# A change to a kernel

A Trainium2 kernel in raw Bass. Each change is traced through the code before it is run; then its result is given, and at the end why.

## The inputs

From the reference program:

~~~python
kernel_name = 'mk_conv_preact_d1_conv_nchw384_6276e6'
_drawn_inputs = setup_inputs
def setup_inputs(seed: int = 0):
    np.random.seed(seed)
    _w = jnp.asarray
    def _rec_inputs():
        import jax
        import jax.numpy as jnp
        _gk = jax.random.key(seed)
        x = -0.0001476 + 0.9999 * jax.random.normal(jax.random.fold_in(_gk, 1), (32, 384, 56, 56), jnp.float32)
        return x
    x = _rec_inputs()
    def _L0_conv_setup():
        import jax, jax.numpy as jnp
        import numpy as np
        C = 384
        def dwconv(x, w, pad_h, pad_w, stride=(1, 1)):
            return jax.lax.conv_general_dilated(x, w, window_strides=stride, padding=((pad_h, pad_h), (pad_w, pad_w)), dimension_numbers=('NCHW', 'OIHW', 'NCHW'), feature_group_count=C)
        key = jax.random.key(seed)
        ks = jax.random.split(key, 12)
        f = lambda k, shape: jax.random.normal(k, shape, dtype=jnp.float32) * 0.05
        return {'x': jax.random.normal(ks[0], (32, C, 56, 56), dtype=jnp.float32), 'w77': f(ks[1], (C, 1, 7, 7)), 'b77': f(ks[2], (C,)), 'w53': f(ks[3], (C, 1, 5, 3)), 'b53': f(ks[4], (C,)), 'w35': f(ks[5], (C, 1, 3, 5)), 'b35': f(ks[6], (C,)), 'w7w': f(ks[7], (C, 1, 1, 7)), 'w7h': f(ks[8], (C, 1, 7, 1)), 'w5w': f(ks[9], (C, 1, 1, 5)), 'w5h': f(ks[10], (C, 1, 5, 1))}
    _L0_conv_all = _L0_conv_setup()
    _L0_conv_in = {k: v for k, v in _L0_conv_all.items() if k in ('w77', 'b77', 'w53', 'b53', 'w35', 'b35', 'w7w', 'w7h', 'w5w', 'w5h', )}
    del _L0_conv_all
    return {
        "x": x,
        "L0_conv_w77": _L0_conv_in["w77"],
        "L0_conv_b77": _L0_conv_in["b77"],
        "L0_conv_w53": _L0_conv_in["w53"],
        "L0_conv_b53": _L0_conv_in["b53"],
        "L0_conv_w35": _L0_conv_in["w35"],
        "L0_conv_b35": _L0_conv_in["b35"],
        "L0_conv_w7w": _L0_conv_in["w7w"],
        "L0_conv_w7h": _L0_conv_in["w7h"],
        "L0_conv_w5w": _L0_conv_in["w5w"],
        "L0_conv_w5h": _L0_conv_in["w5h"],
    }
def setup_inputs(seed=0):
    import zlib
    import numpy as np
    out = dict(_drawn_inputs(seed))
    spreads = {}
    factors = {'L0_conv_w7w': 3.654, 'L0_conv_w7h': 3.761, 'L0_conv_w5w': 4.756, 'L0_conv_w5h': 4.898}
    for name, (base, spread) in spreads.items():
        noise = np.random.default_rng([zlib.crc32(name.encode()), seed]).standard_normal(out[name].shape)
        drawn = base * np.exp(spread * noise) if base else spread * noise
        out[name] = jnp.asarray(drawn.astype(out[name].dtype))
    for name, factor in factors.items():
        out[name] = (out[name] * factor).astype(out[name].dtype)
    return out
~~~

## The kernel

This version passes the check below.

~~~python
import concourse.bass as bass
from concourse import mybir
from contextlib import ExitStack
def kernel_body(nc: bass.Bass, x, w77, b77, w53, b53, w35, b35, w7w, w7h, w5w, w5h, out):
    fp32 = mybir.dt.float32
    fp16 = mybir.dt.float16
    ALU = mybir.AluOpType
    ACT = mybir.ActivationFunctionType
    AX = mybir.AxisListType
    B, C, H, W = x.shape
    P = 128
    GROUPS = 32
    CG = C // GROUPS
    Q = P // B
    ROWS = H // Q
    PIX = ROWS * W
    PAD = 3
    TAPS = 2 * PAD + 1
    IR = ROWS + 2 * PAD
    HALO = PAD * W
    SLOT = IR * W
    TW = 6
    NT = -(-W // TW)
    KP = IR * TW
    ZP = NT * KP
    REST = W - (NT - 1) * TW
    OW = TW + 2 * PAD
    BAND = IR * OW
    SPLIT = 29
    HALVES = ((SPLIT, W), (0, SPLIT))
    BANK = 512
    CB = C // P
    CHUNK = 4
    NCH = CG // CHUNK
    XRING = 3
    AHEAD = XRING * NCH - 1
    STAT = 392
    PER = PIX // STAT
    NSTAT = CG * PER
    LATE = 2
    N_EARLY = NSTAT - (LATE + 1) * PER
    SHARE_AT = 3
    FETCH_AT = 4
    VAR_AT = 6
    ROOT_AT = 6
    SCALE_AT = 7
    PAD_AT = (7, 8, 9)
    N_STAT_STEPS = 7
    EPS = 1e-5
    XSCALE = 256.0
    KSCALE = 16384.0
    taps_strip = nc.dram_tensor("taps_strip", [C * 2 * BAND + BAND], fp16, kind="Internal").ap()
    chan_dram = nc.dram_tensor("chan_dram", [2, C], fp32, kind="Internal").ap()
    stats_dram = nc.dram_tensor("stats_dram", [P, 3], fp32, kind="Internal").ap()
    ctx = ExitStack()
    with ctx:
        def sb(name, shape, dt):
            return ctx.enter_context(nc.sbuf_tensor(name, shape, dt))
        def sem(name):
            return ctx.enter_context(nc.semaphore(name))
        with ExitStack() as early:
            def sb_early(name, shape, dt):
                return early.enter_context(nc.sbuf_tensor(name, shape, dt))
            k77 = sb_early("k77", [P, CB, TAPS, TAPS], fp32)
            k53 = sb_early("k53", [P, CB, 5, 3], fp32)
            k35 = sb_early("k35", [P, CB, 3, 5], fp32)
            k7w = sb_early("k7w", [P, CB, 7], fp32)
            k7h = sb_early("k7h", [P, CB, 7], fp32)
            k5w = sb_early("k5w", [P, CB, 5], fp32)
            k5h = sb_early("k5h", [P, CB, 5], fp32)
            bia = sb_early("bia", [P, 3, CB], fp32)
            outer7 = sb_early("outer7", [P, CB, 7, 7], fp32)
            outer5 = sb_early("outer5", [P, CB, 5, 5], fp32)
            kabs = sb_early("kabs", [P, CB, TAPS * TAPS], fp32)
            kmax = sb_early("kmax", [P, CB], fp32)
            krec = sb_early("krec", [P, CB], fp32)
            chcol = sb_early("chcol", [P, 2, CB], fp32)
            strip = sb_early("strip", [P, CB, 2, BAND], fp16)
        y = sb("y", [P, 2, PIX], fp32)
        xin = sb("xin", [P, XRING, CG, SLOT], fp32)
        z = sb("z", [P, 2, ZP], fp32)
        xT = sb("xT", [P, 3, 2, NT * P], fp16)
        band = sb("band", [P, CG, 2, BAND], fp16)
        chan = sb("chan", [P, 2, C], fp32)
        norm = sb("norm", [P, XRING, 4], fp32)
        bns = sb("bns", [P, NSTAT, 6], fp32)
        triple = sb("triple", [P, 3], fp32)
        quad = sb("quad", [P, Q, 3], fp32)
        mv = sb("mv", [P, 2], fp32)
        tmp = sb("tmp", [P, 4], fp32)
        root = sb("root", [P, 1], fp32)
        warm = sb("warm", [P, 2], fp32)
        pace = sb("pace", [P, 1], fp32)
        outside = sb("outside", [P, 2], fp32)
        inside = sb("inside", [P, 2], fp32)
        ident = sb("ident", [P, P], fp32)
        tail = sb("tail", [1, BAND], fp16)
        tps = ctx.enter_context(nc.psum_tensor("tps", [P, 2, 3 * BANK], fp32))
        cps = ctx.enter_context(nc.psum_tensor("cps", [P, 2, BANK], fp32))
        weights_loaded = sem("weights_loaded")
        strip_zeroed = sem("strip_zeroed")
        ident_zeroed = sem("ident_zeroed")
        ident_ready = sem("ident_ready")
        setup_step = sem("setup_step")
        strip_ready = sem("strip_ready")
        chcol_ready = sem("chcol_ready")
        strip_saved = sem("strip_saved")
        chan_saved = sem("chan_saved")
        chan_loaded = sem("chan_loaded")
        x_loaded = [[sem(f"x_loaded{j}_{k}") for k in range(NCH)] for j in range(XRING)]
        x_stored = [sem(f"x_stored{k}") for k in range(NCH)]
        band_loaded = [sem(f"band_loaded{k}") for k in range(NCH)]
        xin_zeroed = sem("xin_zeroed")
        z_zeroed = sem("z_zeroed")
        warm_set = sem("warm_set")
        outside_ready = sem("outside_ready")
        triple_ready = sem("triple_ready")
        triple_saved = sem("triple_saved")
        quad_loaded = sem("quad_loaded")
        stat_step = sem("stat_step")
        var_ready = sem("var_ready")
        root_ready = sem("root_ready")
        norm_ready = sem("norm_ready")
        pad_ready = sem("pad_ready")
        z_ready = sem("z_ready")
        rest_ready = sem("rest_ready")
        transposed = sem("transposed")
        hi_ready = sem("hi_ready")
        lo_ready = sem("lo_ready")
        half_done = [sem(f"half_done{h}") for h in range(2)]
        y_ready = [sem(f"y_ready{h}") for h in range(2)]
        sum_done = sem("sum_done")
        def wait(eng, semaphore, value):
            if not (type(value) is int and value <= 0):
                eng.wait_ge(semaphore, value)
        def last_group(g):
            return type(g) is int and g == GROUPS - 1
        def later(g, j, i, d):
            g2, j2, i2 = g + (i + d) // CG, j + (i + d) // CG, (i + d) % CG
            return g2, j2, i2, not (type(g2) is int and g2 >= GROUPS)
        def x_rows(q):
            top = max(0, q * ROWS - PAD)
            return top, min(H, (q + 1) * ROWS + PAD) - top
        def y_half(n_slot, h):
            c0, c1 = HALVES[h]
            return y[:, n_slot, :].rearrange("p (r w) -> p r w", w=W)[:, :, c0:c1]
        def c_half(h):
            c0, c1 = HALVES[h]
            return cps[:, h, 0:ROWS * (c1 - c0)].rearrange("p (r w) -> p r w", w=c1 - c0)
        LOOPS = (GROUPS - 1 - XRING) // XRING
        TAIL0 = 1 + LOOPS * XRING
        def all_groups(eng, steps):
            steps(0, 0)
            with eng.Fori(0, LOOPS) as it:
                for jj in range(XRING):
                    steps(it * XRING + (1 + jj), 1 + jj)
            for g in range(TAIL0, GROUPS):
                steps(g, g)
        block = ctx.enter_context(nc.Block())
        @block.sync
        def _(sp):
            small = [(k77[:, :, :, :], w77, 49), (k53[:, :, :, :], w53, 15), (k35[:, :, :, :], w35, 15),
                     (k7w[:, :, :], w7w, 7), (k7h[:, :, :], w7h, 7), (k5w[:, :, :], w5w, 5), (k5h[:, :, :], w5h, 5),
                     (bia[:, 0, :], b77, 1), (bia[:, 1, :], b53, 1), (bia[:, 2, :], b35, 1)]
            def load(g, slot, k):
                for q in range(Q):
                    top, rows = x_rows(q)
                    at = (top - (q * ROWS - PAD)) * W
                    src = bass.AP(x.tensor, (g * CG + k * CHUNK) * H * W + top * W,
                                  [[C * H * W, B], [H * W, CHUNK], [1, rows * W]])
                    sp.dma_start(xin[q::Q, slot, k * CHUNK:(k + 1) * CHUNK, at:at + rows * W],
                                 src).then_inc(x_loaded[slot][k], 16)
            def store(g, slot, k):
                for q in range(Q):
                    dst = bass.AP(out.tensor, (g * CG + k * CHUNK) * H * W + q * PIX,
                                  [[C * H * W, B], [H * W, CHUNK], [1, PIX]])
                    sp.dma_start(dst, xin[q::Q, slot, k * CHUNK:(k + 1) * CHUNK, HALO:HALO + PIX]).then_inc(x_stored[k], 16)
            def load_band(g, k):
                n = CHUNK * 2 * BAND
                dst = band[0:KP, k * CHUNK:(k + 1) * CHUNK, :, :].rearrange("p c a n -> p (c a n)")
                sp.dma_start(dst, bass.AP(taps_strip.tensor, (g * CG + k * CHUNK) * 2 * BAND,
                                          [[OW, IR], [1, TW], [1, n]])).then_inc(band_loaded[k], 16)
            sp.wait_ge(xin_zeroed, 1)
            for k in range(NCH):
                load(0, 0, k)
                if k == 0:
                    for dst, src, n in small:
                        sp.dma_start(dst, bass.AP(src.tensor, 0, [[CB * n, P], [1, CB * n]])).then_inc(weights_loaded, 16)
            sp.wait_ge(xin_zeroed, 2)
            load(1, 1, 0)
            sp.wait_ge(strip_ready, 1)
            sp.wait_ge(strip_zeroed, 1)
            sp.dma_start(bass.AP(taps_strip.tensor, 0, [[CB * 2 * BAND, P], [1, CB * 2 * BAND]]),
                         strip[:, :, :, :]).then_inc(strip_saved, 16)
            sp.dma_start(bass.AP(taps_strip.tensor, C * 2 * BAND, [[BAND, 1], [1, BAND]]),
                         tail[:, :]).then_inc(strip_saved, 16)
            sp.wait_ge(chcol_ready, 1)
            sp.dma_start(bass.AP(chan_dram.tensor, 0, [[CB, P], [C, 2], [1, CB]]), chcol[:, :, :]).then_inc(chan_saved, 16)
            sp.wait_ge(strip_saved, 32)
            load_band(0, 0)
            sp.wait_ge(chan_saved, 16)
            sp.dma_start(chan[:, :, :], bass.AP(chan_dram.tensor, 0, [[0, P], [1, 2 * C]])).then_inc(chan_loaded, 16)
            load_band(0, 1)
            load_band(0, 2)
            for e in range(NCH + 1, AHEAD):
                load(e // NCH, e // NCH, e % NCH)
            def steps(g, j):
                for k in range(NCH):
                    ahead = k + AHEAD
                    g2, k2 = g + ahead // NCH, ahead % NCH
                    if not last_group(g):
                        wait(sp, half_done[1], g * CG + (k + 1) * CHUNK)
                        load_band(g + 1, k)
                    if not (type(g2) is int and g2 >= GROUPS):
                        before = g if k else g - 1
                        wait(sp, x_stored[(k - 1) % NCH], (before + 1) * (16 * Q))
                        load(g2, (j + ahead // NCH) % XRING, k2)
                    wait(sp, sum_done, g * CG + (k + 1) * CHUNK)
                    store(g, j % XRING, k)
            all_groups(sp, steps)
            for k in range(NCH):
                sp.wait_ge(x_stored[k], GROUPS * (16 * Q))
        @block.gpsimd
        def _(pool):
            for j in range(XRING):
                nc.gpsimd.memset(xin[:, j, :, 0:HALO], 0.0)
                last = nc.gpsimd.memset(xin[:, j, :, HALO + PIX:SLOT], 0.0)
                if j == 0:
                    last.then_inc(xin_zeroed, 1)
                    nc.gpsimd.memset(ident[:, :], 0.0).then_inc(ident_zeroed, 1)
            last.then_inc(xin_zeroed, 1)
            nc.gpsimd.memset(tail[:, :], 0.0)
            nc.gpsimd.memset(strip[:, :, :, :], 0.0).then_inc(strip_zeroed, 1)
            pool.wait_ge(ident_zeroed, 1)
            nc.gpsimd.affine_select(out=ident[:, :], in_=ident[:, :], compare_op=ALU.not_equal, fill=1.0,
                                    base=0, pattern=[[-1, P]], channel_multiplier=1).then_inc(ident_ready, 1)
            nc.gpsimd.memset(z[:, :, :], 0.0).then_inc(z_zeroed, 1)
            def pads(g, j, k):
                for side, at in ((0, 0), (1, HALO + PIX)):
                    rows = xin[:, j % XRING, k * CHUNK:(k + 1) * CHUNK, at:at + HALO]
                    last = nc.gpsimd.tensor_scalar(rows, rows, inside[:, side:side + 1],
                                                   norm[:, j % XRING, 2 + side:3 + side], ALU.mult, ALU.add)
                last.then_inc(pad_ready, 1)
            def normalise_rest(g, j, i):
                cols = z[:, i % 2, :]
                cols = bass.AP(cols.tensor, cols.offset + (NT - 1) * KP + (IR - 1) * TW + REST - 1,
                               [cols.ap[0], [-TW, IR], [-1, REST]])
                nc.gpsimd.tensor_scalar(cols, xin[:, j % XRING, i, :].rearrange("p (r w) -> p r w", w=W)[:, :, 0:REST],
                                        norm[:, j % XRING, 0:1], norm[:, j % XRING, 1:2], ALU.mult, ALU.add).then_inc(rest_ready, 1)
            pool.wait_ge(outside_ready, 1)
            pool.wait_ge(norm_ready, 1)
            for k in range(NCH):
                pads(0, 0, k)
            pool.wait_ge(pad_ready, NCH)
            pool.wait_ge(z_zeroed, 1)
            for i in range(4):
                if i >= 2:
                    pool.wait_ge(transposed, i - 1)
                normalise_rest(0, 0, i)
            def steps(g, j):
                for i in range(CG):
                    n = g * CG + i
                    g2, j2, i2, there = later(g, j, i, 4)
                    if there:
                        pool.wait_ge(pad_ready, g2 * NCH + (i2 // CHUNK + 1))
                        pool.wait_ge(transposed, n + 3)
                    padded = i in PAD_AT and not last_group(g)
                    if padded:
                        pool.wait_ge(norm_ready, g + 2)
                    for h in range(2):
                        pool.wait_ge(y_ready[h], n + 1)
                    xs = xin[:, j % XRING, i, HALO:HALO + PIX]
                    nc.gpsimd.tensor_tensor(xs, xs, y[:, i % 2, :], ALU.add).then_inc(sum_done, 1)
                    if there:
                        normalise_rest(g2, j2, i2)
                    if padded:
                        pads(g + 1, j + 1, PAD_AT.index(i))
            all_groups(pool, steps)
        @block.scalar
        def _(act):
            def share_triples(g):
                act.wait_ge(triple_ready, g + 1)
                act.dma_start(bass.AP(stats_dram.tensor, 0, [[3, P], [1, 3]]), triple[:, :]).then_inc(triple_saved, 16)
            def fetch_quads(g):
                act.wait_ge(triple_saved, (g + 1) * 16)
                act.dma_start(quad[:, :, :].rearrange("p q v -> p (q v)"),
                              bass.AP(stats_dram.tensor, 0, [[3 * Q, B], [0, Q], [1, 3 * Q]])).then_inc(quad_loaded, 16)
            def standard_deviation(g):
                act.wait_ge(var_ready, g + 1)
                nc.scalar.activation(root[:, :], tmp[:, 0:1], ACT.Sqrt).then_inc(root_ready, 1)
            def normalise(g, j, i):
                n = g * CG + i
                act.wait_ge(pad_ready, g * NCH + (i // CHUNK + 1))
                wait(act, transposed, n - 1)
                tiles = z[:, i % 2, :]
                tiles = bass.AP(tiles.tensor, tiles.offset + (NT - 1) * KP - 1, [tiles.ap[0], [-KP, NT - 1], [-TW, IR], [-1, TW]])
                rows = xin[:, j % XRING, i, :].rearrange("p (r w) -> p r w", w=W)[:, :, REST:W]
                nc.scalar.activation(tiles, rows.rearrange("p r (t c) -> p t r c", c=TW), ACT.Identity,
                                     bias=norm[:, j % XRING, 1:2], scale=norm[:, j % XRING, 0:1]).then_inc(z_ready, 1)
            def high(g, i):
                n = g * CG + i
                act.wait_ge(transposed, n + 1)
                wait(act, half_done[1], n - 2)
                nc.scalar.activation(xT[0:KP, i % 3, 0, :], tps[0:KP, i % 2, 0:NT * P], ACT.Copy).then_inc(hi_ready, 1)
            def second_half(g, i):
                n = g * CG + i
                act.wait_ge(half_done[1], n + 1)
                wait(act, sum_done, n - 1)
                nc.scalar.activation(y_half(i % 2, 1), c_half(1), ACT.Identity, bias=chan[:, 1, bass.ds(n, 1)],
                                     scale=chan[:, 0, bass.ds(n, 1)]).then_inc(y_ready[1], 1)
            act.wait_ge(warm_set, 1)
            nc.scalar.activation(warm[:, 1:2], warm[:, 0:1], ACT.Sqrt)
            share_triples(0)
            fetch_quads(0)
            standard_deviation(0)
            act.wait_ge(z_zeroed, 1)
            normalise(0, 0, 0)
            normalise(0, 0, 1)
            for i in range(3):
                high(0, i)
                if i < 2:
                    normalise(0, 0, i + 2)
            act.wait_ge(chan_loaded, 16)
            def steps(g, j):
                late = 1 if type(g) is int and g == 0 else 0
                for i in range(CG):
                    second_half(g, i)
                    g2, j2, i2, there = later(g, j, i, 3)
                    if there:
                        high(g2, i2)
                    g2, j2, i2, there = later(g, j, i, 4)
                    if there:
                        normalise(g2, j2, i2)
                    if not last_group(g):
                        if i - late == SHARE_AT:
                            share_triples(g + 1)
                        if i - late == FETCH_AT:
                            fetch_quads(g + 1)
                        if i - late == ROOT_AT:
                            standard_deviation(g + 1)
            all_groups(act, steps)
        @block.vector
        def _(dve):
            done = [0]
            def link(ins):
                done[0] += 1
                ins.then_inc(setup_step, 1)
                dve.wait_ge(setup_step, done[0])
            nc.vector.memset(warm[:, 0:1], 1.0).then_inc(warm_set, 1)
            link(nc.vector.memset(triple[:, 0:1], 1.0))
            dve.wait_ge(ident_ready, 1)
            quarters = ident[:, :].rearrange("p (b q) -> p q b", q=Q)
            nc.vector.tensor_reduce(outside[:, 0:1], quarters[:, 0, :], AX.X, ALU.add)
            link(nc.vector.tensor_reduce(outside[:, 1:2], quarters[:, Q - 1, :], AX.X, ALU.add))
            nc.vector.tensor_scalar(inside[:, :], outside[:, :], -1.0, 1.0, ALU.mult, ALU.add).then_inc(outside_ready, 1)
            def statistics(g, j, s):
                i, part = s // PER, s % PER
                if s == 0:
                    wait(dve, triple_ready, g)
                if s % (CHUNK * PER) == 0:
                    if type(g) is int:
                        count = g // XRING + 1
                    else:
                        count = loads_in_loop(j)
                    dve.wait_ge(x_loaded[j % XRING][i // CHUNK], count * (16 * Q))
                at = HALO + part * STAT
                return nc.vector.bn_stats(bns[:, s, :], xin[:, j % XRING, i, at:at + STAT])
            trip = [None]
            def loads_in_loop(j):
                return trip[0] + (j // XRING + 1)
            def aggregate(g):
                dve.wait_ge(stat_step, g * N_STAT_STEPS + 1)
                nc.vector.memset(pace[:, :], 0.0)
                nc.vector.bn_aggr(triple[:, 1:3], bns[:, :, :].rearrange("p s v -> p (s v)")).then_inc(triple_ready, 1)
            ve, r0, u = tmp[:, 0:1], tmp[:, 1:2], tmp[:, 2:3]
            def variance(g, j):
                dve.wait_ge(quad_loaded, (g + 1) * 16)
                nc.vector.memset(pace[:, :], 0.0)
                nc.vector.bn_aggr(mv[:, :], quad[:, :, :].rearrange("p q v -> p (q v)")).then_inc(stat_step, 1)
                dve.wait_ge(stat_step, g * N_STAT_STEPS + 2)
                nc.vector.tensor_scalar(ve, mv[:, 1:2], EPS, None, ALU.add).then_inc(var_ready, 1)
                nc.vector.tensor_scalar(norm[:, j % XRING, 2:4], outside[:, :], mv[:, 0:1], None, ALU.mult).then_inc(stat_step, 1)
            def scale_and_shift(g, j):
                step = g * N_STAT_STEPS + 2
                nrm = norm[:, j % XRING, :]
                dve.wait_ge(root_ready, g + 1)
                nc.vector.reciprocal(r0, root[:, :]).then_inc(stat_step, 1)
                dve.wait_ge(stat_step, step + 2)
                nc.vector.scalar_tensor_tensor(out=u, in0=r0, scalar=ve, in1=r0, op0=ALU.mult, op1=ALU.mult).then_inc(stat_step, 1)
                dve.wait_ge(stat_step, step + 3)
                nc.vector.tensor_scalar(u, u, -0.5 * XSCALE, 1.5 * XSCALE, ALU.mult, ALU.add).then_inc(stat_step, 1)
                dve.wait_ge(stat_step, step + 4)
                nc.vector.tensor_tensor(nrm[:, 0:1], r0, u, ALU.mult).then_inc(stat_step, 1)
                dve.wait_ge(stat_step, step + 5)
                nc.vector.scalar_tensor_tensor(out=nrm[:, 1:2], in0=mv[:, 0:1], scalar=-1.0, in1=nrm[:, 0:1],
                                               op0=ALU.mult, op1=ALU.mult).then_inc(norm_ready, 1)
            def low(g, i):
                n = g * CG + i
                dve.wait_ge(hi_ready, n + 1)
                nc.vector.tensor_tensor(xT[0:KP, i % 3, 1, :], tps[0:KP, i % 2, 0:NT * P], xT[0:KP, i % 3, 0, :],
                                        ALU.subtract).then_inc(lo_ready, 1)
            def first_half(g, i):
                n = g * CG + i
                dve.wait_ge(half_done[0], n + 1)
                wait(dve, sum_done, n - 1)
                nc.vector.tensor_scalar(y_half(i % 2, 0), c_half(0), chan[:, 0, bass.ds(n, 1)], chan[:, 1, bass.ds(n, 1)],
                                        ALU.mult, ALU.add).then_inc(y_ready[0], 1)
            for s in range(CHUNK * PER):
                statistics(0, 0, s)
            dve.wait_ge(weights_loaded, 160)
            nc.vector.tensor_tensor(outer7[:, :, :, :], k7h[:, :, :].unsqueeze(3).to_broadcast([P, CB, 7, 7]),
                                    k7w[:, :, :].unsqueeze(2).to_broadcast([P, CB, 7, 7]), ALU.mult)
            link(nc.vector.tensor_tensor(outer5[:, :, :, :], k5h[:, :, :].unsqueeze(3).to_broadcast([P, CB, 5, 5]),
                                         k5w[:, :, :].unsqueeze(2).to_broadcast([P, CB, 5, 5]), ALU.mult))
            link(nc.vector.tensor_tensor(k77[:, :, 1:6, 2:5], k77[:, :, 1:6, 2:5], k53[:, :, :, :], ALU.add))
            link(nc.vector.tensor_tensor(k77[:, :, 2:5, 1:6], k77[:, :, 2:5, 1:6], k35[:, :, :, :], ALU.add))
            link(nc.vector.tensor_tensor(k77[:, :, :, :], k77[:, :, :, :], outer7[:, :, :, :], ALU.add))
            link(nc.vector.tensor_tensor(k77[:, :, 1:6, 1:6], k77[:, :, 1:6, 1:6], outer5[:, :, :, :], ALU.add))
            flat = k77[:, :, :, :].rearrange("p c a b -> p c (a b)")
            link(nc.vector.scalar_tensor_tensor(out=kabs[:, :, :], in0=flat, scalar=-1.0, in1=flat, op0=ALU.mult, op1=ALU.max))
            link(nc.vector.tensor_reduce(kmax[:, :], kabs[:, :, :], AX.X, ALU.max))
            link(nc.vector.tensor_scalar(kmax[:, :], kmax[:, :], 1e-30, None, ALU.max))
            link(nc.vector.reciprocal(krec[:, :], kmax[:, :]))
            link(nc.vector.tensor_scalar(krec[:, :], krec[:, :], KSCALE, None, ALU.mult))
            link(nc.vector.tensor_tensor(kabs[:, :, :], flat, krec[:, :].unsqueeze(2).to_broadcast([P, CB, 49]), ALU.mult))
            dve.wait_ge(strip_zeroed, 1)
            hi, lo = [strip[:, :, part, :].rearrange("p c (a b) -> p c a b", b=OW)[:, :, IR - TAPS:, OW - TAPS:]
                      for part in range(2)]
            scaled = kabs[:, :, :].rearrange("p c (a b) -> p c a b", b=TAPS)
            link(nc.vector.tensor_copy(hi, scaled))
            nc.vector.tensor_tensor(lo, scaled, hi, ALU.subtract).then_inc(strip_ready, 1)
            nc.vector.tensor_scalar(chcol[:, 0, :], kmax[:, :], 1.0 / (KSCALE * XSCALE), None, ALU.mult)
            link(nc.vector.tensor_tensor(bia[:, 0, :], bia[:, 0, :], bia[:, 1, :], ALU.add))
            nc.vector.tensor_tensor(chcol[:, 1, :], bia[:, 0, :], bia[:, 2, :], ALU.add).then_inc(chcol_ready, 1)
            for s in range(CHUNK * PER, NSTAT):
                last = statistics(0, 0, s)
            last.then_inc(stat_step, 1)
            aggregate(0)
            variance(0, 0)
            scale_and_shift(0, 0)
            for s in range(CHUNK * PER):
                statistics(1, 1, s)
            low(0, 0)
            low(0, 1)
            dve.wait_ge(chan_loaded, 16)
            def steps(g, j):
                first = type(g) is int and g == 0
                late = 1 if first else 0
                more = [not (type(g) is int and g + d >= GROUPS) for d in range(3)]
                if first:
                    pieces = [(1, s) for s in range(CHUNK * PER, NSTAT)] + [(2, s) for s in range(N_EARLY)]
                    a, b = NSTAT - CHUNK * PER, LATE + late + 1
                    upto = [a * (i + 1) // b if i < b else a + N_EARLY * max(0, i - 5) // (CG - 6) for i in range(CG)]
                else:
                    pieces = [(1, s) for s in range(N_EARLY, NSTAT)] + [(2, s) for s in range(N_EARLY)]
                    upto = [PER * (i + 1) for i in range(CG)]
                for i in range(CG):
                    first_half(g, i)
                    g2, j2, i2, there = later(g, j, i, 2)
                    if there:
                        low(g2, i2)
                    if more[1] and i - late == VAR_AT:
                        variance(g + 1, j + 1)
                    if more[1] and i - late == SCALE_AT:
                        scale_and_shift(g + 1, j + 1)
                    for d, s in pieces[upto[i - 1] if i else 0:upto[i]]:
                        if more[d]:
                            last = statistics(g + d, j + d, s)
                    if more[1] and i - late == LATE:
                        last.then_inc(stat_step, 1)
                        aggregate(g + 1)
            steps(0, 0)
            with dve.Fori(0, LOOPS) as it:
                trip[0] = it
                for jj in range(XRING):
                    steps(it * XRING + (1 + jj), 1 + jj)
            for g in range(TAIL0, GROUPS):
                steps(g, g)
        @block.tensor
        def _(pe):
            def transpose(g, i):
                n = g * CG + i
                pe.wait_ge(z_ready, n + 1)
                pe.wait_ge(rest_ready, n + 1)
                wait(pe, lo_ready, n - 1)
                for t in range(NT):
                    last = nc.tensor.transpose(tps[0:KP, i % 2, t * P:(t + 1) * P], z[:, i % 2, t * KP:(t + 1) * KP], ident[:, :])
                last.then_inc(transposed, 1)
            spans = [[], []]
            for t in range(NT):
                reach = W - (t + 1) * TW - PAD
                for h, (c0, c1) in enumerate(HALVES):
                    a, b = max(reach, c0), min(reach + OW, c1)
                    if a < b:
                        spans[h].append((t, a - c0, b - a, a - reach))
            def convolve(g, i):
                n = g * CG + i
                pe.wait_ge(hi_ready, n + 1)
                for h in range(2):
                    wait(pe, y_ready[h], n)
                    dst = c_half(h)
                    mats = [band[0:KP, i, part, :].rearrange("p (r w) -> p r w", w=OW)[:, 0:ROWS, :] for part in range(2)]
                    for t, col, cols, off in spans[h]:
                        for part in range(2):
                            nc.tensor.matmul(dst[:, :, col:col + cols], xT[0:KP, i % 3, 0, t * P:(t + 1) * P],
                                             mats[part][:, :, off:off + cols], start=(t, part) == (spans[h][0][0], 0), stop=False,
                                             skip_group_check=True)
                    pe.wait_ge(lo_ready, n + 1)
                    for t, col, cols, off in spans[h]:
                        last = nc.tensor.matmul(dst[:, :, col:col + cols], xT[0:KP, i % 3, 1, t * P:(t + 1) * P],
                                                mats[0][:, :, off:off + cols], start=False, stop=t == spans[h][-1][0],
                                                skip_group_check=True)
                    last.then_inc(half_done[h], 1)
            pe.wait_ge(ident_ready, 1)
            transpose(0, 0)
            transpose(0, 1)
            def steps(g, j):
                for i in range(CG):
                    g2, j2, i2, there = later(g, j, i, 2)
                    if there:
                        transpose(g2, i2)
                    if i % CHUNK == 0:
                        pe.wait_ge(band_loaded[i // CHUNK], (g + 1) * 16)
                    convolve(g, i)
            all_groups(pe, steps)
_INS = ['x', 'L0_conv_w77', 'L0_conv_b77', 'L0_conv_w53', 'L0_conv_b53', 'L0_conv_w35', 'L0_conv_b35',
        'L0_conv_w7w', 'L0_conv_w7h', 'L0_conv_w5w', 'L0_conv_w5h']
def kernel(**inputs):
    import numpy as _np
    import concourse.bacc as _bacc
    from concourse import mybir as _mybir
    from concourse.bass_utils import run_bass_kernel_spmd as _run
    nc = _bacc.Bacc("TRN2", target_bir_lowering=False, num_devices=1)
    arrays, args = {}, []
    for name in _INS:
        a = _np.asarray(inputs[name])
        if a.ndim == 4 and name != 'x':
            a = a[:, :, ::-1, ::-1]
        a = _np.ascontiguousarray(a)
        arrays[f"in_{name}_dram"] = a
        args.append(nc.dram_tensor(f"in_{name}_dram", a.shape, _mybir.dt.from_np(a.dtype), kind="ExternalInput").ap())
    shape = arrays["in_x_dram"].shape
    args.append(nc.dram_tensor("out_0_dram", shape, _mybir.dt.float32, kind="ExternalOutput").ap())
    kernel_body(nc, *args)
    r = _run(nc, [arrays], core_ids=[0])
    return r.results[0]["out_0_dram"]
~~~

## The check

Each version is built for the chip and then run in the instruction-level simulator with its race detector on. The run must end, and the outputs must be finite and agree with the reference within bounds. A version can fail by a data race, a semaphore race, a deadlock, NaN or inf, wrong values, a read of memory that it has not written, or a refusal by the build. The simulator fills memory that was never written with NaN and refuses most reads of bytes that still belong to an earlier tile.

## Change 1, to the kernel above

~~~diff
--- before.py
+++ after.py
@@ -39,19 +39,17 @@
     NSTAT = CG * PER
     LATE = 2
     N_EARLY = NSTAT - (LATE + 1) * PER
-    SHARE_AT = 3
-    FETCH_AT = 4
-    VAR_AT = 6
-    ROOT_AT = 6
-    SCALE_AT = 7
+    SPREAD_AT = 5
+    VAR_AT = 5
+    ROOT_AT = 5
+    SCALE_AT = 6
     PAD_AT = (7, 8, 9)
-    N_STAT_STEPS = 7
+    N_STAT_STEPS = 8
     EPS = 1e-5
     XSCALE = 256.0
     KSCALE = 16384.0
     taps_strip = nc.dram_tensor("taps_strip", [C * 2 * BAND + BAND], fp16, kind="Internal").ap()
     chan_dram = nc.dram_tensor("chan_dram", [2, C], fp32, kind="Internal").ap()
-    stats_dram = nc.dram_tensor("stats_dram", [P, 3], fp32, kind="Internal").ap()
     ctx = ExitStack()
     with ctx:
         def sb(name, shape, dt):
@@ -85,18 +83,24 @@
         norm = sb("norm", [P, XRING, 4], fp32)
         bns = sb("bns", [P, NSTAT, 6], fp32)
         triple = sb("triple", [P, 3], fp32)
+        spread = sb("spread", [P, Q, 3], fp32)
         quad = sb("quad", [P, Q, 3], fp32)
+        image = sb("image", [P, B], fp32)
+        same = sb("same", [P, P], fp32)
         mv = sb("mv", [P, 2], fp32)
         tmp = sb("tmp", [P, 4], fp32)
         root = sb("root", [P, 1], fp32)
         warm = sb("warm", [P, 2], fp32)
         pace = sb("pace", [P, 1], fp32)
+        quarter = sb("quarter", [P, Q], fp32)
         outside = sb("outside", [P, 2], fp32)
         inside = sb("inside", [P, 2], fp32)
         ident = sb("ident", [P, P], fp32)
         tail = sb("tail", [1, BAND], fp16)
         tps = ctx.enter_context(nc.psum_tensor("tps", [P, 2, 3 * BANK], fp32))
         cps = ctx.enter_context(nc.psum_tensor("cps", [P, 2, BANK], fp32))
+        SPREAD_SLOT = (SPREAD_AT + 2) % 2
+        qps = tps[:, SPREAD_SLOT, NT * P:NT * P + 3 * Q]
         weights_loaded = sem("weights_loaded")
         strip_zeroed = sem("strip_zeroed")
         ident_zeroed = sem("ident_zeroed")
@@ -110,13 +114,15 @@
         x_loaded = [[sem(f"x_loaded{j}_{k}") for k in range(NCH)] for j in range(XRING)]
         x_stored = [sem(f"x_stored{k}") for k in range(NCH)]
         band_loaded = [sem(f"band_loaded{k}") for k in range(NCH)]
-        xin_zeroed = sem("xin_zeroed")
+        above_zeroed = sem("above_zeroed")
+        below_zeroed = sem("below_zeroed")
         z_zeroed = sem("z_zeroed")
         warm_set = sem("warm_set")
         outside_ready = sem("outside_ready")
         triple_ready = sem("triple_ready")
-        triple_saved = sem("triple_saved")
-        quad_loaded = sem("quad_loaded")
+        same_ready = sem("same_ready")
+        spread_ready = sem("spread_ready")
+        quad_ready = sem("quad_ready")
         stat_step = sem("stat_step")
         var_ready = sem("var_ready")
         root_ready = sem("root_ready")
@@ -147,6 +153,9 @@
         def c_half(h):
             c0, c1 = HALVES[h]
             return cps[:, h, 0:ROWS * (c1 - c0)].rearrange("p (r w) -> p r w", w=c1 - c0)
+        ZERO_PARTS = [(0, 0, CHUNK), (0, CHUNK, CG)] + [(j, 0, CG) for j in range(1, XRING)]
+        def zeroed_part(e):
+            return 1 if e == 0 else e // NCH + 2
         LOOPS = (GROUPS - 1 - XRING) // XRING
         TAIL0 = 1 + LOOPS * XRING
         def all_groups(eng, steps):
@@ -159,9 +168,6 @@
         block = ctx.enter_context(nc.Block())
         @block.sync
         def _(sp):
-            small = [(k77[:, :, :, :], w77, 49), (k53[:, :, :, :], w53, 15), (k35[:, :, :, :], w35, 15),
-                     (k7w[:, :, :], w7w, 7), (k7h[:, :, :], w7h, 7), (k5w[:, :, :], w5w, 5), (k5h[:, :, :], w5h, 5),
-                     (bia[:, 0, :], b77, 1), (bia[:, 1, :], b53, 1), (bia[:, 2, :], b35, 1)]
             def load(g, slot, k):
                 for q in range(Q):
                     top, rows = x_rows(q)
@@ -180,30 +186,14 @@
                 dst = band[0:KP, k * CHUNK:(k + 1) * CHUNK, :, :].rearrange("p c a n -> p (c a n)")
                 sp.dma_start(dst, bass.AP(taps_strip.tensor, (g * CG + k * CHUNK) * 2 * BAND,
                                           [[OW, IR], [1, TW], [1, n]])).then_inc(band_loaded[k], 16)
-            sp.wait_ge(xin_zeroed, 1)
+            for e in range(AHEAD):
+                part = zeroed_part(e)
+                sp.wait_ge(above_zeroed, part)
+                sp.wait_ge(below_zeroed, part)
+                load(e // NCH, e // NCH, e % NCH)
+            sp.wait_ge(strip_saved, 32)
             for k in range(NCH):
-                load(0, 0, k)
-                if k == 0:
-                    for dst, src, n in small:
-                        sp.dma_start(dst, bass.AP(src.tensor, 0, [[CB * n, P], [1, CB * n]])).then_inc(weights_loaded, 16)
-            sp.wait_ge(xin_zeroed, 2)
-            load(1, 1, 0)
-            sp.wait_ge(strip_ready, 1)
-            sp.wait_ge(strip_zeroed, 1)
-            sp.dma_start(bass.AP(taps_strip.tensor, 0, [[CB * 2 * BAND, P], [1, CB * 2 * BAND]]),
-                         strip[:, :, :, :]).then_inc(strip_saved, 16)
-            sp.dma_start(bass.AP(taps_strip.tensor, C * 2 * BAND, [[BAND, 1], [1, BAND]]),
-                         tail[:, :]).then_inc(strip_saved, 16)
-            sp.wait_ge(chcol_ready, 1)
-            sp.dma_start(bass.AP(chan_dram.tensor, 0, [[CB, P], [C, 2], [1, CB]]), chcol[:, :, :]).then_inc(chan_saved, 16)
-            sp.wait_ge(strip_saved, 32)
-            load_band(0, 0)
-            sp.wait_ge(chan_saved, 16)
-            sp.dma_start(chan[:, :, :], bass.AP(chan_dram.tensor, 0, [[0, P], [1, 2 * C]])).then_inc(chan_loaded, 16)
-            load_band(0, 1)
-            load_band(0, 2)
-            for e in range(NCH + 1, AHEAD):
-                load(e // NCH, e // NCH, e % NCH)
+                load_band(0, k)
             def steps(g, j):
                 for k in range(NCH):
                     ahead = k + AHEAD
@@ -222,18 +212,15 @@
                 sp.wait_ge(x_stored[k], GROUPS * (16 * Q))
         @block.gpsimd
         def _(pool):
-            for j in range(XRING):
-                nc.gpsimd.memset(xin[:, j, :, 0:HALO], 0.0)
-                last = nc.gpsimd.memset(xin[:, j, :, HALO + PIX:SLOT], 0.0)
-                if j == 0:
-                    last.then_inc(xin_zeroed, 1)
+            for part, (j, i0, i1) in enumerate(ZERO_PARTS):
+                nc.gpsimd.memset(xin[:, j, i0:i1, 0:HALO], 0.0).then_inc(above_zeroed, 1)
+                if part == 0:
                     nc.gpsimd.memset(ident[:, :], 0.0).then_inc(ident_zeroed, 1)
-            last.then_inc(xin_zeroed, 1)
+                    pool.wait_ge(ident_zeroed, 1)
+                    nc.gpsimd.affine_select(out=ident[:, :], in_=ident[:, :], compare_op=ALU.not_equal, fill=1.0,
+                                            base=0, pattern=[[-1, P]], channel_multiplier=1).then_inc(ident_ready, 1)
             nc.gpsimd.memset(tail[:, :], 0.0)
             nc.gpsimd.memset(strip[:, :, :, :], 0.0).then_inc(strip_zeroed, 1)
-            pool.wait_ge(ident_zeroed, 1)
-            nc.gpsimd.affine_select(out=ident[:, :], in_=ident[:, :], compare_op=ALU.not_equal, fill=1.0,
-                                    base=0, pattern=[[-1, P]], channel_multiplier=1).then_inc(ident_ready, 1)
             nc.gpsimd.memset(z[:, :, :], 0.0).then_inc(z_zeroed, 1)
             def pads(g, j, k):
                 for side, at in ((0, 0), (1, HALO + PIX)):
@@ -249,14 +236,17 @@
                                         norm[:, j % XRING, 0:1], norm[:, j % XRING, 1:2], ALU.mult, ALU.add).then_inc(rest_ready, 1)
             pool.wait_ge(outside_ready, 1)
             pool.wait_ge(norm_ready, 1)
-            for k in range(NCH):
-                pads(0, 0, k)
-            pool.wait_ge(pad_ready, NCH)
+            pads(0, 0, 0)
+            pool.wait_ge(pad_ready, 1)
             pool.wait_ge(z_zeroed, 1)
-            for i in range(4):
-                if i >= 2:
-                    pool.wait_ge(transposed, i - 1)
-                normalise_rest(0, 0, i)
+            normalise_rest(0, 0, 0)
+            normalise_rest(0, 0, 1)
+            pads(0, 0, 1)
+            pool.wait_ge(transposed, 1)
+            normalise_rest(0, 0, 2)
+            pool.wait_ge(transposed, 2)
+            normalise_rest(0, 0, 3)
+            pads(0, 0, 2)
             def steps(g, j):
                 for i in range(CG):
                     n = g * CG + i
@@ -278,13 +268,6 @@
             all_groups(pool, steps)
         @block.scalar
         def _(act):
-            def share_triples(g):
-                act.wait_ge(triple_ready, g + 1)
-                act.dma_start(bass.AP(stats_dram.tensor, 0, [[3, P], [1, 3]]), triple[:, :]).then_inc(triple_saved, 16)
-            def fetch_quads(g):
-                act.wait_ge(triple_saved, (g + 1) * 16)
-                act.dma_start(quad[:, :, :].rearrange("p q v -> p (q v)"),
-                              bass.AP(stats_dram.tensor, 0, [[3 * Q, B], [0, Q], [1, 3 * Q]])).then_inc(quad_loaded, 16)
             def standard_deviation(g):
                 act.wait_ge(var_ready, g + 1)
                 nc.scalar.activation(root[:, :], tmp[:, 0:1], ACT.Sqrt).then_inc(root_ready, 1)
@@ -308,34 +291,42 @@
                 wait(act, sum_done, n - 1)
                 nc.scalar.activation(y_half(i % 2, 1), c_half(1), ACT.Identity, bias=chan[:, 1, bass.ds(n, 1)],
                                      scale=chan[:, 0, bass.ds(n, 1)]).then_inc(y_ready[1], 1)
+            small = [(k77[:, :, :, :], w77, 49), (k53[:, :, :, :], w53, 15), (k35[:, :, :, :], w35, 15),
+                     (k7w[:, :, :], w7w, 7), (k7h[:, :, :], w7h, 7), (k5w[:, :, :], w5w, 5), (k5h[:, :, :], w5h, 5),
+                     (bia[:, 0, :], b77, 1), (bia[:, 1, :], b53, 1), (bia[:, 2, :], b35, 1)]
+            for dst, src, n in small:
+                act.dma_start(dst, bass.AP(src.tensor, 0, [[CB * n, P], [1, CB * n]])).then_inc(weights_loaded, 16)
             act.wait_ge(warm_set, 1)
             nc.scalar.activation(warm[:, 1:2], warm[:, 0:1], ACT.Sqrt)
-            share_triples(0)
-            fetch_quads(0)
+            act.wait_ge(strip_ready, 1)
+            act.wait_ge(strip_zeroed, 1)
+            act.dma_start(bass.AP(taps_strip.tensor, 0, [[CB * 2 * BAND, P], [1, CB * 2 * BAND]]),
+                          strip[:, :, :, :]).then_inc(strip_saved, 16)
+            act.dma_start(bass.AP(taps_strip.tensor, C * 2 * BAND, [[BAND, 1], [1, BAND]]),
+                          tail[:, :]).then_inc(strip_saved, 16)
+            act.wait_ge(chcol_ready, 1)
+            act.dma_start(bass.AP(chan_dram.tensor, 0, [[CB, P], [C, 2], [1, CB]]), chcol[:, :, :]).then_inc(chan_saved, 16)
+            act.wait_ge(chan_saved, 16)
+            act.dma_start(chan[:, :, :], bass.AP(chan_dram.tensor, 0, [[0, P], [1, 2 * C]])).then_inc(chan_loaded, 16)
             standard_deviation(0)
             act.wait_ge(z_zeroed, 1)
-            normalise(0, 0, 0)
-            normalise(0, 0, 1)
-            for i in range(3):
-                high(0, i)
-                if i < 2:
-                    normalise(0, 0, i + 2)
+            for i in range(4):
+                normalise(0, 0, i)
+                if i >= 2:
+                    high(0, i - 2)
+            high(0, 2)
             act.wait_ge(chan_loaded, 16)
             def steps(g, j):
                 late = 1 if type(g) is int and g == 0 else 0
                 for i in range(CG):
                     second_half(g, i)
+                    g2, j2, i2, there = later(g, j, i, 4)
+                    if there:
+                        normalise(g2, j2, i2)
                     g2, j2, i2, there = later(g, j, i, 3)
                     if there:
                         high(g2, i2)
-                    g2, j2, i2, there = later(g, j, i, 4)
-                    if there:
-                        normalise(g2, j2, i2)
                     if not last_group(g):
-                        if i - late == SHARE_AT:
-                            share_triples(g + 1)
-                        if i - late == FETCH_AT:
-                            fetch_quads(g + 1)
                         if i - late == ROOT_AT:
                             standard_deviation(g + 1)
             all_groups(act, steps)
@@ -346,12 +337,17 @@
                 done[0] += 1
                 ins.then_inc(setup_step, 1)
                 dve.wait_ge(setup_step, done[0])
+            for j, i0, i1 in ZERO_PARTS:
+                nc.vector.memset(xin[:, j, i0:i1, HALO + PIX:SLOT], 0.0).then_inc(below_zeroed, 1)
             nc.vector.memset(warm[:, 0:1], 1.0).then_inc(warm_set, 1)
             link(nc.vector.memset(triple[:, 0:1], 1.0))
             dve.wait_ge(ident_ready, 1)
-            quarters = ident[:, :].rearrange("p (b q) -> p q b", q=Q)
-            nc.vector.tensor_reduce(outside[:, 0:1], quarters[:, 0, :], AX.X, ALU.add)
-            link(nc.vector.tensor_reduce(outside[:, 1:2], quarters[:, Q - 1, :], AX.X, ALU.add))
+            nc.vector.tensor_reduce(image[:, :], ident[:, :].rearrange("p (b q) -> p b q", q=Q), AX.X, ALU.add)
+            link(nc.vector.tensor_reduce(quarter[:, :], ident[:, :].rearrange("p (b q) -> p q b", q=Q), AX.X, ALU.add))
+            nc.vector.tensor_copy(same[:, :].rearrange("p (b q) -> p b q", q=Q),
+                                  image[:, :].unsqueeze(2).to_broadcast([P, B, Q])).then_inc(same_ready, 1)
+            nc.vector.tensor_copy(outside[:, 0:1], quarter[:, 0:1])
+            link(nc.vector.tensor_copy(outside[:, 1:2], quarter[:, Q - 1:Q]))
             nc.vector.tensor_scalar(inside[:, :], outside[:, :], -1.0, 1.0, ALU.mult, ALU.add).then_inc(outside_ready, 1)
             def statistics(g, j, s):
                 i, part = s // PER, s % PER
@@ -372,16 +368,21 @@
                 dve.wait_ge(stat_step, g * N_STAT_STEPS + 1)
                 nc.vector.memset(pace[:, :], 0.0)
                 nc.vector.bn_aggr(triple[:, 1:3], bns[:, :, :].rearrange("p s v -> p (s v)")).then_inc(triple_ready, 1)
+                dve.wait_ge(triple_ready, g + 1)
+                nc.vector.tensor_tensor(spread[:, :, :], quarter[:, :].unsqueeze(2).to_broadcast([P, Q, 3]),
+                                        triple[:, :].unsqueeze(1).to_broadcast([P, Q, 3]), ALU.mult).then_inc(spread_ready, 1)
             ve, r0, u = tmp[:, 0:1], tmp[:, 1:2], tmp[:, 2:3]
             def variance(g, j):
-                dve.wait_ge(quad_loaded, (g + 1) * 16)
+                dve.wait_ge(quad_ready, g + 1)
+                nc.vector.tensor_copy(quad[:, :, :].rearrange("p q v -> p (q v)"), qps).then_inc(stat_step, 1)
+                dve.wait_ge(stat_step, g * N_STAT_STEPS + 2)
                 nc.vector.memset(pace[:, :], 0.0)
                 nc.vector.bn_aggr(mv[:, :], quad[:, :, :].rearrange("p q v -> p (q v)")).then_inc(stat_step, 1)
-                dve.wait_ge(stat_step, g * N_STAT_STEPS + 2)
+                dve.wait_ge(stat_step, g * N_STAT_STEPS + 3)
                 nc.vector.tensor_scalar(ve, mv[:, 1:2], EPS, None, ALU.add).then_inc(var_ready, 1)
                 nc.vector.tensor_scalar(norm[:, j % XRING, 2:4], outside[:, :], mv[:, 0:1], None, ALU.mult).then_inc(stat_step, 1)
             def scale_and_shift(g, j):
-                step = g * N_STAT_STEPS + 2
+                step = g * N_STAT_STEPS + 3
                 nrm = norm[:, j % XRING, :]
                 dve.wait_ge(root_ready, g + 1)
                 nc.vector.reciprocal(r0, root[:, :]).then_inc(stat_step, 1)
@@ -511,14 +512,23 @@
                                                 mats[0][:, :, off:off + cols], start=False, stop=t == spans[h][-1][0],
                                                 skip_group_check=True)
                     last.then_inc(half_done[h], 1)
+            def share_triples(g):
+                pe.wait_ge(spread_ready, g + 1)
+                nc.tensor.matmul(qps, same[:, :], spread[:, :, :].rearrange("p q v -> p (q v)"),
+                                 start=True, stop=True).then_inc(quad_ready, 1)
             pe.wait_ge(ident_ready, 1)
+            pe.wait_ge(same_ready, 1)
+            share_triples(0)
             transpose(0, 0)
             transpose(0, 1)
             def steps(g, j):
+                late = 1 if type(g) is int and g == 0 else 0
                 for i in range(CG):
                     g2, j2, i2, there = later(g, j, i, 2)
                     if there:
                         transpose(g2, i2)
+                    if i - late == SPREAD_AT and not last_group(g):
+                        share_triples(g + 1)
                     if i % CHUNK == 0:
                         pe.wait_ge(band_loaded[i // CHUNK], (g + 1) * 16)
                     convolve(g, i)
~~~

### Trace

1. Hunks in order.
- Constants: SHARE_AT and FETCH_AT become SPREAD_AT=5, VAR_AT/ROOT_AT=5, SCALE_AT=6, N_STAT_STEPS=8. `stats_dram` goes.
- SBUF gains `spread`, `image`, `same`, `quarter`. `qps` is a view of `tps`, slot (5+2)%2=1.
- Semaphores: `above_zeroed`/`below_zeroed` replace `xin_zeroed`; `same_ready`, `spread_ready`, `quad_ready` replace the two DMA ones.
- SP: the loads wait per zeroed part; weight, strip and channel DMAs move to the ACT queue.
- Pool: zeroes only the top halos; the first pads and rests interleave.
- ACT: normalise now precedes high.
- DVE: zeroes the bottom halos, builds `same`, `quarter` and `spread`, copies `qps` to `quad`.
- PE: a new fp32 matmul, `share_triples`.

2. Space. ROWS=14, IR=20, NT=10, KP=120. Main buffers: xin 161280, y 6272, z 9600, xT 15360, band 11520, chan 3072, together 207104 bytes. The rest: norm 48, bns 576, triple 12, spread 48, quad 48, image 128, same 512, ident 512, tail 480, and about 72 of small columns: 2436. The total of 209540 is under about 208 KiB even with small padding. The early tensors total 5676 bytes and lie below y's 6272, so the change does not move that overlap.

3. Zeroing. ZERO_PARTS is (0,0..4), (0,4..12), (1,all), (2,all). `zeroed_part` gives 1 for e=0, 2 for e=1,2, 3 for e=3..5, 4 for e=6,7. Both semaphores are awaited before each load, so each halo is zero before its DMA. Pool's first pads read bottoms that DVE wrote; `pool.wait_ge(norm_ready, 1)` follows DVE's memsets and its `x_loaded` waits. Closed.

4. Moved DMAs. `weights_loaded` still gets 10*16=160. Strip waits `strip_ready` and `strip_zeroed`; chan waits `chan_saved`; the band loads on SP wait `strip_saved` 32. The conditions survive the move.

5. Stat counting. Per group the increments are: last statistics, quad copy, bn_aggr, norm 2:4, reciprocal, u, u, nrm 0: eight. Waits are 8g+1, +2, +3, then step=8g+3 with step+2..step+5, that is 5..8. They agree, and each value has one producer.

6. The sharing itself. `same[k,m]` is 1 where k and m belong to one image. `spread[k,q,:]` is quarter[k,q]*triple[k,:], so row m of the product lists the four triples of its image, as the former fetch did. The operands are fp32 in SBUF, the output is PSUM, and DVE evacuates it. `spread` for g+1 is overwritten only after `variance(g)` waited `quad_ready`. Setup: `link` follows the quarter reduce before its readers, and PE waits `same_ready`. Values are right.

7. Does swapping normalise and high deadlock? `normalise(n+4)` waits transposed n+3, given by PE at step n+1 after `convolve(n)`; its z, rest and lo needs come from earlier steps. At start: normalise 0 and 1, transpose 0, normalise 2, high 0, normalise 3, high 1, high 2, where transposed 3 needs lo_ready 1, which `low(0,0)` supplies. Pool gives `pad_ready` 1 before rest 0, and rests 2 and 3 wait transposed 1 and 2. At i=5 ACT waits `var_ready` after DVE's low(7) and PE's share, both reachable. In group 0 everything sits one later. Pads at i=7 wait `norm_ready`, given at DVE step 6 or 7. No cycle.

8. Where does `qps` lie? `tps` has 3*512 fp32 columns per slot: slot 1 is three banks, the third holding columns 1024..1535. `qps` takes 1280..1291 of it; transposes t=8,9 take 1024..1279 of the same bank. Bytes are disjoint but the bank is shared. The Trainium skill's PSUM page says that two engines in one bank and quadrant at once collide even on disjoint columns, so order between PE, ACT and DVE there matters.

9. First use, group 0 statistics: PE writes `qps`, then DVE copies it. transpose(0,1) touches this bank only after `z_ready` 2, which needs `norm_ready`-gated pads, after the copy. Closed by that chain.

10. A middle group, say g=1. At i=5, transpose(g,7) writes slot 1 after `lo_ready` covers tile 5, so earlier readers are finished. Its last instruction increments `transposed`; then share issues. ACT's `high(7)` needs only `transposed` for tile 7 and half_done[1], not `quad_ready`. It reads `tps[0:KP, 1, 0:1280]`, third bank included. Does anything hold it until the share matmul ends? No line does; the increment sits before the share.

11. Group 0 with late=1: share(1) comes at i=6, after transpose(0,8), which is in slot 0, while SPREAD_SLOT stays 1. Slot 1 then holds tile 7. The waits passed by PE are z_ready 9, rest_ready 9, lo_ready 7 (tiles 0..6), spread_ready 2 (DVE step 3), and convolve(5)'s hi_ready/lo_ready 6 and y_ready 5. None covers `high(0,7)` (hi_ready 8) or `low(0,7)` (lo_ready 8). ACT now runs normalise(8) before high(7), so z_ready 9 does not imply high(7). A PE write into that bank is unordered with both readers.

12. The read of `qps`: for g>=1, DVE at i=5 runs low(7), then the variance copy. PE's transpose(9) at i=7 writes slot 1 and waits `lo_ready` for tile 7, which precedes the copy in DVE's queue. convolve(6) waits only y_ready of tile 5 and hi and lo of tile 6. So the copy and transpose(9) are also unordered in this bank.

13. Weighing. Arithmetic, counts, space and progress hold. The remaining defect is PE against ACT/DVE in slot 1's third bank, met first in group 0 around i=6 and repeated each group. It depends on the check ordering by bank rather than by bytes: with convolve(5) lying between in group 0, actual overlap may be rare there, and the bytes never overlap. An unordered bank conflict is the likeliest failure; a pass remains plausible.

Verdict before the run: it fails with a data race (chance of passing: 40 in 100).

### Result

The version failed with a data race.

~~~text
PsumBankConflict: PSUM bank conflict (core 0): PE WRITE(tps) and the earlier DVE READ(tps) both use PSUM bank 5, partitions 0-31, and nothing orders them: the earlier instruction is DVE instruction #107 and engine PE is only synchronized with DVE instructions through #105.
Prior Instruction I-3148 : DVE TensorTensor wait:S[hi_ready]>=8 out=[dt.float16@xT_set+3840:[[7680, 120], [1, 1280]]] in=[dt.float32@tps_set+1536:[[3072, 120], [1, 1280]], dt.float16@xT_set+2560:[[7680, 120], [1, 1280]]] op=AluOpType.subtract  update:S[lo_ready]++1
Current Instruction I-4790 :  PE Matmult wait:S[spread_ready]>=2 out=[dt.float32@tps_set+2816:[[3072, 128], [1, 12]]] in=[dt.float32@spread_set:[[12, 128], [1, 12]], dt.float32@same_set:[[128, 128], [1, 128]]] start_tensor_calc=True stop_tensor_calc=True tile_size=(128, 128) tile_position=(0, 0)  update:S[quad_ready]++1
~~~

## Trying a fix

Steps 10 to 12 found this. The message pairs group 0's `share_triples(1)`, waiting `spread_ready`>=2, with `low(0, 7)`, waiting `hi_ready`>=8, in PSUM bank 5: disjoint columns, no order. A repair that keeps `qps` in this bank must order the share before tile 7's readers and the `qps` copy before `transpose(g, 9)`, in group 0 too.

~~~diff
--- before.py
+++ after.py
@@ -523,11 +523,13 @@
             transpose(0, 1)
             def steps(g, j):
-                late = 1 if type(g) is int and g == 0 else 0
                 for i in range(CG):
+                    if i == SPREAD_AT and not last_group(g):
+                        pe.wait_ge(lo_ready, g * CG + i + 1)
+                        share_triples(g + 1)
+                    if i == SPREAD_AT + 2 and not last_group(g):
+                        pe.wait_ge(stat_step, (g + 1) * N_STAT_STEPS + 2)
                     g2, j2, i2, there = later(g, j, i, 2)
                     if there:
                         transpose(g2, i2)
-                    if i - late == SPREAD_AT and not last_group(g):
-                        share_triples(g + 1)
                     if i % CHUNK == 0:
                         pe.wait_ge(band_loaded[i // CHUNK], (g + 1) * 16)
~~~

The share now follows tile 5's readers and precedes tile 7's `transposed` increment, so `high` and `low` of tile 7 come after it. The `stat_step` wait puts the `qps` copy before tile 9's transposes. DVE gives that count at step 5, or 6 in group 0, before PE's step 7, so no cycle appears. Transposes leave columns 1280..1291 alone. A second fault hidden elsewhere in this large change is the main risk; a pass is likely. Chance of passing: 87 in 100.

The patched version passed the check.

The pass confirms that every access to slot 1's third bank is now ordered in the check; the patched version was not run on a chip. The patch cures the fault. The "must" in the try was too strict: with the share behind `convolve(g, 5)`, for example, a wait for tile 7's `lo_ready` before it would have ordered it after both of tile 7's readers instead. The early share and the `stat_step` wait were tested only together, so neither is proven alone. Given up are the later share in group 0, now at i=5, and the freedom of tile 9's transposes to run before the `qps` copy.

## Why change 1 failed

The deciding rule, from the Trainium skill's PSUM page, is that engines must be ordered by bank and quadrant, not by bytes. Before the change only the transposes wrote this bank. Their `lo_ready` wait covered both readers of the slot, since `low` itself waits `hi_ready`. A chip's results could be wrong on an overlapping schedule (not run).

The trace in hindsight. Steps 8 and 11 decided it: the shared third bank, then tile 7's readers left uncovered.

Step 7 is false in "given by PE at step n+1 after `convolve(n)`": `transposed` reaches n+3 with `transpose(n+2)`, at PE step n and before `convolve(n)`. Its finding of no cycle still stands.

Step 13's "actual overlap may be rare" was a guess. Its doubt whether the check orders by bank or by bytes is settled: by bank.

The further pairs, `high` against the share and the copy against `transpose(9)` in step 12, were not reported. The patched version keeps `qps` in `tps` and orders both.

To carry over. When a small matmul result is put in the unused columns of a PSUM bank, check that every other engine's access to that bank, in the quadrants written, is ordered either before or after the write, whichever columns it touches. Check also that the new reader is ordered against the next write to that bank and those quadrants.
